# A change to a kernel

A Trainium2 kernel in raw Bass. Each change is traced through the code before it is run; then its result is given, and at the end why.

## The inputs

From the reference program:

~~~python
kernel_name = 'mk_gnn_resnorm_d4_gnn_r64_1b889c'
~~~

The reference program's inputs, by name, type and shape:

~~~text
x: float32 [100000, 64]
src: int32 [50000]
dst: int32 [50000]
edge_attr_32: float32 [50000, 32]
edge_weight: float32 [50000]
L0_gnn_u: float32 [16, 1]
L0_gnn_W1: float32 [97, 128]
L0_gnn_b1: float32 [128]
L0_gnn_W2: float32 [128, 64]
L0_gnn_b2: float32 [64]
L1_gnn_init_weight: float32 [2, 64, 64]
L1_gnn_weight: float32 [1, 2, 64, 64]
L1_gnn_root_weight: float32 [2, 2, 64, 64]
L1_gnn_bias: float32 [2, 2, 64]
L2_gnn_W: float32 [64, 64]
L2_gnn_b: float32 [64]
L3_gnn_weight: float32 [64, 64]
L3_gnn_bias: float32 [64]
~~~

## The kernel

This version passes the check below. Parts that the changes do not touch are left out, as marked.

~~~python
import concourse.bass as bass
from concourse import mybir
from contextlib import ExitStack
F32 = mybir.dt.float32
F16 = mybir.dt.float16
BF16 = mybir.dt.bfloat16
I32 = mybir.dt.int32
ALU = mybir.AluOpType
ACT = mybir.ActivationFunctionType
AX = mybir.AxisListType.X
P = 128
N = 100000
E = 50000
D = 64
A = 32
HID = 128
TB = 4
NB = -(-E // (P * TB))
NB += NB % 2
NT = NB * TB
EP = NT * P
TURNS = NB // 2
QT = NT // 4
LO = 256
# ... lines 25 to 41 stand in the diff
        body(j, False, False)
    body(TURNS - 1, False, True)
def wait(eng, sem, value):
    if not (isinstance(value, int) and value <= 0):
        eng.wait_ge(sem, value)
def hold(eng, sem, value, tick):
    eng.wait_ge(sem, value)
    if not isinstance(value, int):
        eng.sem_inc(tick, 1)
class Chain:
    def __init__(self, eng, sem, per):
        self.eng, self.sem, self.per = eng, sem, per
    def step(self, k):
        self.base, self.n = k * self.per, 0
    def link(self, ins):
        ins.then_inc(self.sem, 1)
        self.n += 1
        self.eng.wait_ge(self.sem, self.base + self.n)
    def close(self):
        for _ in range(self.per - self.n):
            self.eng.sem_inc(self.sem, 1)
        self.n = self.per
class Build:
    def __init__(self, nc, ctx):
        self.nc, self.ctx, self.own = nc, ctx, []
    def sb(self, name, shape, dt, ctx=None):
        return (ctx or self.ctx).enter_context(self.nc.sbuf_tensor(name, shape, dt))
    def ps(self, name, shape, dt, ctx):
        return ctx.enter_context(self.nc.psum_tensor(name, shape, dt))
    def sem(self, name, ctx=None):
        sem = self.nc.alloc_semaphore(name)
        if ctx is not None:
            self.own.append(sem)
        return sem
# ... lines 76 to 80 left out
        return self.nc.dram_tensor(name, shape, F32, kind="Internal").ap()
def setup_phase(b, g, src, dst, w, weights):
    nc = b.nc
    with ExitStack() as c:
# ... lines 85 to 94 left out
        padded = b.sem("padded", c)
# ... lines 96 to 105 left out
        with nc.Block() as block:
            @block.gpsimd
            def _(pool):
# ... lines 109 to 113 left out
                nc.gpsimd.affine_select(out=g.ident[:, :], in_=g.ident[:, :], compare_op=ALU.not_equal, fill=1.0,
                                        base=0, pattern=[[-1, P]], channel_multiplier=1).then_inc(made, 1)
                nc.gpsimd.affine_select(out=g.before[:, :], in_=g.before[:, :], compare_op=ALU.is_gt, fill=0.0,
                                        base=0, pattern=[[1, P]], channel_multiplier=-1).then_inc(made, 1)
                nc.gpsimd.affine_select(out=g.since[:, :], in_=g.since[:, :], compare_op=ALU.is_ge, fill=0.0,
# ... lines 119 to 125 stand in the diff
                        n = min(QT, full - q * QT)
                        sp.dma_start(to[0:n, q, :], a[q * QT * P:(q * QT + n) * P].rearrange("(t p) -> t p", p=P)
                                     ).then_inc(loaded, 16)
                    sp.dma_start(to[full - 3 * QT:full - 3 * QT + 1, 3, 0:rest],
# ... lines 130 to 136 stand in the diff
                         (g.w1u[:, :], W["W1"][3 * A:3 * A + 1, :]), (g.uval[:, :], W["u0"]),
                         (g.b2[:, :], W["b2"].rearrange("(p a) -> p a", p=1).broadcast_to([P, D])),
                         (g.conv_b[:, :], W["bias0"].rearrange("p k o -> p (k o)").broadcast_to([P, 2 * D])),
# ... lines 140 to 150 stand in the diff
            @block.vector
            def _(dve):
                ch = Chain(dve, dv, 0)
                ch.step(0)
# ... lines 155 to 160 stand in the diff
                nc.vector.tensor_copy(g.iota16[:, :], iota_i[:, :])
                nc.vector.tensor_copy(g.pos[:, :], pos_i[:, :])
                dve.wait_ge(loaded, 16 * 15)
                for k in range(2):
                    nc.vector.tensor_copy(rows_f[:, k], rows_i[:, k]).then_inc(cast, 1)
                for k, to in enumerate((g.src, g.dst, g.w)):
# ... lines 167 to 176 left out
                ch.link(nc.vector.tensor_tensor(g.hb[:, :], small[:, 0, 0:1], g.b1[:, :], ALU.add))
                nc.vector.tensor_scalar(hbase[:, :], g.hb[:, :], 0.0, None, ALU.max).then_inc(rows_ready, 1)
                dve.wait_ge(small_done, 2)
                ch.link(nc.vector.memset(g.fill_m[:, :, D:D + 1], 0.0))
                nc.vector.tensor_tensor(g.base[0:1, :], small[0:1, 1, 0:D], g.b2[0:1, :], ALU.add).then_inc(rows_ready, 1)
                dve.wait_ge(small_done, 3)
# ... lines 183 to 194 stand in the diff
                pe.wait_ge(loaded, 16 * 15)
                pe.wait_ge(cast, 2)
                for k in range(3):
                    for q in range(4):
                        last = nc.tensor.transpose(tr[:, k, q * QT:(q + 1) * QT], rows_f[:, k, q, :],
                                                   g.ident[0:QT, 0:QT])
# ... lines 201 to 207 stand in the diff
                nc.tensor.matmul(small[0:1, 1, 0:D], hbase[:, :], g.w2[:, :], start=True, stop=True
                                 ).then_inc(small_done, 1)
# ... lines 210 to 212 left out
def hist_phase(b, g):
    nc = b.nc
    keys = [(g.lo[0], LO, g.first[0]), (g.hi[0], HI, g.first[1]), (g.lo[1], LO, g.first[2]), (g.hi[1], HI, g.first[3])]
    with ExitStack() as c:
# ... lines 217 to 223 left out
        with nc.Block() as block:
            @block.vector
            def _(dve):
                def body(j, first, last):
                    for s in range(2):
                        if not first:
                            dve.wait_ge(hot_used, 2 * j + s - 1)
                        for i in range(TB):
                            for k, (digit, n, _) in enumerate(keys):
                                ins = nc.vector.tensor_scalar(hot[:, s, i, k, 0:n], g.iota16[:, 0:n],
                                                              digit[:, bass.ds((2 * j + s) * TB + i, 1)], None,
                                                              ALU.is_equal)
                        ins.then_inc(hot_ready, 1)
                turns(dve, body)
                ch = Chain(dve, chain, 0)
# ... lines 239 to 246 left out
            def _(pe):
                def body(j, first, last):
                    for s in range(2):
                        wait(pe, hot_ready, 2 * j + s + 1)
                        for i in range(TB):
                            for k, (_, n, _) in enumerate(keys):
                                opens = first and s == 0 and i == 0
                                closes = last and s == 1 and i == TB - 1
                                ins = nc.tensor.matmul(acc[:, k, 0:n], g.ones_b[:, :], hot[:, s, i, k, 0:n],
                                                       start=opens, stop=closes, skip_group_check=True)
                        ins.then_inc(hot_used, 1)
                turns(pe, body)
def radix_phase(b, g, name, rows_in, make, width, digit, buckets, first_pos, out, fill):
    nc = b.nc
    loads_w = 0 if rows_in is None else rows_in.shape[1]
    with ExitStack() as c:
        rows = b.sb(name + "_rows", [P, 2, TB, width], F32, c)
# ... lines 264 to 279 left out
        with nc.Block() as block:
            @block.sync
            def _(sp):
                if rows_in is None:
                    return
                def body(j, first, last):
                    for s in range(2):
# ... lines 287 to 291 left out
                        if last and s == 1 and E < EP and loads_w == A:
                            lo = (NB - 1) * TB * P
                            whole = (E - lo) // P
# ... lines 295 to 326 left out
            def _(dve):
                nc.vector.memset(rows[:, :, :, :], 0.0).then_inc(cleared, 1)
# ... lines 329 to 340 left out
                def body(j, first, last):
                    for s in range(2):
# ... lines 343 to 348 left out
                        if make:
                            ins.then_inc(made, 1)
# ... lines 351 to 377 left out
def tables_phase(b, g, o, rows, cols):
    nc = b.nc
    key_at = 0 if o.name == "S" else 1
    with ExitStack() as c:
# ... lines 382 to 393 left out
        stored = b.sem(o.name + "_stored", c)
        n_loads = 9
        with nc.Block() as block:
            @block.sync
            def _(sp):
# ... lines 399 to 406 left out
                sp.dma_start(nxt[0:P - 1, NT - 1, :], rows[EP - P + 1:EP, cols:cols + 4]).then_inc(loaded, 16)
                hold(sp, rows_ready, 1, g.sp_tick)
                for q in range(4):
                    k = QT if q < 3 else QT - 1
                    sp.dma_start(o.flags[q * QT * P + 1:(q * QT + k) * P + 1].rearrange("(t p) -> t p", p=P),
                                 flag_rows[0:k, q, :]).then_inc(stored, 16)
                sp.dma_start(o.flags[EP - P + 1:EP].rearrange("(t p) -> t p", t=1),
                             flag_rows[QT - 1:QT, 3, 0:P - 1]).then_inc(stored, 16)
                sp.dma_start(o.flags[0:1].rearrange("(t p) -> t p", t=1), zero[:, :]).then_inc(stored, 16)
                hold(sp, stored, 16 * 6, g.sp_tick)
            @block.vector
            def _(dve):
                ch = Chain(dve, ch_sem, 0)
# ... lines 420 to 441 left out
    blk = 2 * j + s
# ... lines 443 to 451 left out
        root = b.sb("deg_root", [P, 2, TB], F32, c)
# ... lines 453 to 456 left out
        stage = b.sb("deg_stage", [P, 2, TB, 2], F32, c)
# ... lines 458 to 464 left out
        root_ready = b.sem("deg_root_ready", c)
        chain = b.sem("deg_chain", c)
        stage_ready = b.sem("deg_stage_ready", c)
# ... lines 468 to 553 left out
def edge_mlp_phase(b, g, o, rows, table):
    nc = b.nc
    with ExitStack() as c:
# ... lines 557 to 564 left out
        stage = b.sb("mlp_stage", [P, 2, TB, D + 1], F32, c)
        root = b.sb("mlp_root", [P, TB], F32, c)
# ... lines 567 to 569 left out
        res = b.ps("mlp_res", [P, 2, 512], F32, c)
# ... lines 571 to 579 left out
        root_ready = b.sem("mlp_root_ready", c)
        stage_ready = b.sem("mlp_stage_ready", c)
# ... lines 582 to 584 left out
        with nc.Block() as block:
# ... lines 586 to 640 left out
            def _(dve):
# ... lines 642 to 646 left out
                def finish(j, s, first):
# ... lines 648 to 658 left out
                    nc.vector.reciprocal(stage[:, s, :, D], root[:, :]).then_inc(stage_ready, 1)
# ... lines 660 to 695 left out
def message_phase(b, g, o, name, table, width, factor_at, weight, out, bias=None, scale_out=False, saved=None):
    nc = b.nc
    with ExitStack() as c:
# ... lines 699 to 705 left out
        stage = b.sb(name + "_stage", [P, 2, TB, D], F32, c)
        scaled = b.sb(name + "_scaled", [P, TB, D], F32, c)
        turned = b.ps(name + "_turned", [D, 2, TB * P], F32, c)
        res = b.ps(name + "_res", [P, 2, 512], F32, c)
# ... lines 710 to 720 left out
        scaled_ready = b.sem(name + "_scaled_ready", c)
        stage_ready = b.sem(name + "_stage_ready", c)
        zeroed = b.sem(name + "_zeroed", c)
        store = saved is not None
        slot_sent = 16 if store else 16 * TB
        with nc.Block() as block:
# ... lines 727 to 766 left out
            def _(act):
                if not store:
                    return
                def body(j, first, last):
                    for s in range(2):
# ... lines 772 to 775 left out
                        act.wait_ge(stage_ready, 2 * j + s + 1)
# ... lines 777 to 783 left out
            def _(pe):
                def body(j, first, last):
                    for s in range(2):
# ... lines 787 to 790 left out
                        for i in range(TB):
                            ins = nc.tensor.transpose(turned[:, s, i * P:(i + 1) * P], msg[:, s, i, :],
                                                      g.ident[:, :])
                        ins.then_inc(turned_ready, 1)
# ... lines 795 to 797 left out
                        for i in range(TB):
                            if weight is None:
                                ins = nc.tensor.transpose(res[:, s, i * D:(i + 1) * D], tot[:, s, i * P:(i + 1) * P],
                                                          g.ident[0:D, 0:D])
                            else:
                                ins = nc.tensor.matmul(res[:, s, i * D:(i + 1) * D], tot[:, s, i * P:(i + 1) * P],
                                                       weight[:, :], start=True, stop=True)
                        ins.then_inc(res_ready, 1)
                turns(pe, body)
            @block.vector
            def _(dve):
# ... lines 809 to 815 left out
                def body(j, first, last):
                    for s in range(2):
                        blk = 2 * j + s
                        at = bass.ds(blk * TB, TB)
# ... lines 820 to 850 left out
                        if scale_out:
                            nc.vector.tensor_tensor(scaled[:, :, :], r, o.root[:, at].unsqueeze(2)
                                                    .broadcast_to([P, TB, D]), ALU.mult).then_inc(scaled_ready, 1)
                            dve.wait_ge(scaled_ready, blk + 1)
                            r = scaled[:, :, :]
                        if bias is None:
                            nc.vector.tensor_copy(stage[:, s], r).then_inc(stage_ready, 1)
                        else:
                            nc.vector.tensor_tensor(stage[:, s], r, bias[:, :].unsqueeze(1).broadcast_to([P, TB, D]),
                                                    ALU.add).then_inc(stage_ready, 1)
                turns(dve, body)
def conv_phase(b, g, o, rows, table, out):
    nc = b.nc
    W2 = 2 * D
    with ExitStack() as c:
# ... lines 866 to 871 left out
        hid = b.sb("conv_hid", [P, TB, W2], F32, c)
        msg = b.sb("conv_msg", [P, 2, TB, W2], F32, c)
# ... lines 874 to 879 stand in the diff
        res = b.ps("conv_res", [P, 2, 512], F32, c)
        flags_in = [b.sem(f"conv_flags_in{s}", c) for s in range(2)]
        aux_in = [b.sem(f"conv_aux_in{s}", c) for s in range(2)]
        x_in = [b.sem(f"conv_x_in{s}", c) for s in range(2)]
# ... lines 884 to 890 left out
        pre_ready = b.sem("conv_pre_ready", c)
# ... lines 892 to 897 left out
        stage_ready = b.sem("conv_stage_ready", c)
        zeroed = b.sem("conv_zeroed", c)
        with nc.Block() as block:
# ... lines 901 to 931 left out
            def _(sp):
                def body(j, first, last):
                    for s in range(2):
# ... lines 935 to 940 left out
                        sp.dma_start(pair[:, s, :, D:W2], r[:, :, 0:D]).then_inc(x_in[s], 16)
# ... lines 942 to 944 left out
            def _(act):
                def body(j, first, last):
                    for s in range(2):
                        blk = 2 * j + s
                        act.wait_ge(pt_ready, blk + 1)
                        if not first:
                            act.wait_ge(pre_ready, blk - 1)
                        nc.scalar.activation(lhs[:, s, :], pt[:, s, :], ACT.Copy).then_inc(lhs_ready, 1)
                turns(act, body)
            @block.tensor
            def _(pe):
                def body(j, first, last):
                    for s in range(2):
# ... lines 958 to 962 left out
                        for i in range(TB):
                            ins = nc.tensor.transpose(pt[:, s, i * P:(i + 1) * P], pair[:, s, i, :], g.ident[:, :])
                        ins.then_inc(pt_ready, 1)
# ... lines 966 to 968 left out
                        for i in range(TB):
                            ins = nc.tensor.matmul(pre[:, s, i * P:(i + 1) * P], lhs[:, s, i * P:(i + 1) * P],
                                                   g.conv0[:, :], start=True, stop=True)
                        ins.then_inc(pre_ready, 1)
# ... lines 973 to 975 left out
                        for i in range(TB):
                            ins = nc.tensor.transpose(turned[:, s, i * P:(i + 1) * P], msg[:, s, i, :],
                                                      g.ident[:, :])
                        ins.then_inc(turned_ready, 1)
# ... lines 980 to 982 left out
                        for i in range(TB):
                            ins = nc.tensor.matmul(res[:, s, i * P:(i + 1) * P], tot[:, s, i * P:(i + 1) * P],
                                                   g.conv1[:, :], start=True, stop=True)
                        ins.then_inc(res_ready, 1)
                turns(pe, body)
            @block.vector
            def _(dve):
# ... lines 990 to 997 left out
                def body(j, first, last):
                    for s in range(2):
                        blk = 2 * j + s
                        at = bass.ds(blk * TB, TB)
# ... lines 1002 to 1009 left out
                        dve.wait_ge(pre_ready, blk + 1)
# ... lines 1011 to 1017 left out
                        nc.vector.scalar_tensor_tensor(msg[:, s], hid[:, :, :], 0.0,
                                                       fac[:, :].unsqueeze(2).broadcast_to([P, TB, W2]),
                                                       ALU.max, ALU.mult).then_inc(msg_ready, 1)
# ... lines 1021 to 1030 left out
                            places(j + 1, s)
                        if not first:
                            dve.wait_ge(sent[s], 16 * TB * j)
# ... lines 1034 to 1118 stand in the diff
                        sp.dma_start(es[0:p, s, 0:n, :], node_rows(extra, k, tail)).then_inc(e_in[s], 16)
                def store(k, s, tail):
                    p, n = sizes(tail)
                    hold(sp, row_ready, k + 1, g.sp_tick)
# ... lines 1123 to 1219 stand in the diff
                        if extra is not None:
                            act.wait_ge(e_in[s], arrived(k, s))
                        for at, which, place, w in aux:
                            ins = nc.scalar.activation(row[0:p, s, 0:n, at:at + w],
# ... lines 1224 to 1251 stand in the diff
    def __init__(self, b, name):
        self.name = name
# ... lines 1254 to 1256 left out
        self.root = b.sb(name + "_root_table", [P, NT], F32)
        self.flags = b.dram(name + "_flags_dram", [EP])
# ... lines 1259 to 1265 stand in the diff
        b = Build(nc, ctx)
        g = Globals()
        g.pool_tick = b.sem("pool_tick")
        g.pe_tick = b.sem("pe_tick")
        g.sp_tick = b.sem("sp_tick")
        g.ident = b.sb("ident", [P, P], F32)
        g.before = b.sb("before", [P, P], BF16)
# ... lines 1273 to 1280 left out
        g.lo = [b.sb(f"lo{k}", [P, NT], F32) for k in range(2)]
        g.hi = [b.sb(f"hi{k}", [P, NT], F32) for k in range(2)]
# ... lines 1283 to 1288 left out
        g.hb = b.sb("hb", [HID, 1], F32)
        g.b2 = b.sb("b2", [P, D], F32)
# ... lines 1291 to 1297 stand in the diff
        g.l3b = b.sb("l3b", [P, D], F32)
        g.base = b.sb("base", [1, D], F32)
# ... lines 1300 to 1306 stand in the diff
        s_half = b.dram("s_half", [EP, SROW])
        s_rows = b.dram("s_rows", [EP, SROW])
        d_half = b.dram("d_half", [EP, DROW])
        d_rows = b.dram("d_rows", [EP, DROW])
        m0 = b.dram("m0", [N, D + 1])
        nd = b.dram("nd", [N, 2])
        x1 = b.dram("x1", [N, R1])
        x1_edges = b.dram("x1_edges", [EP, R1])
        sums1 = b.dram("sums1", [EP + 1, D])
        m1 = b.dram("m1", [N, 2 * D])
# ... lines 1317 to 1319 left out
        m3 = b.dram("m3", [N, D])
        setup_phase(b, g, src, dst, w, {
            "W1": W1, "u0": u[0:1, :], "W2": W2, "b1": b1, "b2": b2, "init": init, "weight": weight, "root": root,
            "bias0": bias[0:1], "bias1": bias[1:2], "l2W": l2W, "l2b": l2b, "l3W": l3W, "l3b": l3b})
        b.clear()
        hist_phase(b, g)
        b.clear()
# ... lines 1327 to 1344 stand in the diff
        b.clear()
        radix_phase(b, g, "s2", s_half, [], SROW, None, HI, g.first[1], s_rows, fill_last)
        b.clear()
        radix_phase(b, g, "d1", None, [(0, g.src), (1, g.dst), (2, g.w), (3, g.hi[1])], DROW,
                    g.lo[1], LO, g.first[2], d_half, fill_m1)
# ... lines 1350 to 1394 left out
~~~

## The check

Each version is built for the chip and then run in the instruction-level simulator with its race detector on. The run must end, and the outputs must be finite and agree with the reference within bounds. A version can fail by a data race, a semaphore race, a deadlock, NaN or inf, wrong values, a read of memory that it has not written, or a refusal by the build. The simulator fills memory that was never written with NaN and refuses most reads of bytes that still belong to an earlier tile. The race detector takes semaphore waits and drains, with what follows from them, as order. Queue order serves between TensorE's matmuls and transposes, except in the row-tile case below; on another engine it does not order a compute instruction's write after an earlier compute instruction's read, whatever the distance. It also counts as data races, when nothing orders them, two engines on one PSUM bank and 32-partition quadrant, reads included; two matmuls from different row tiles of one tiling mode into one bank and quadrant; and two Pool instructions in which different Q7 cores both read or both write the same 16 partitions, the cores being counted from each operand's start partition. A wait on an engine's compute instruction covers its earlier compute instructions. Most reads of SBUF or PSUM bytes last written under another tensor's name are refused, padding included.

## Change 1, to the kernel above

~~~diff
--- before.py
+++ after.py
@@ -25,17 +25,20 @@
 HI = -(-N // LO)
 PADKEY = HI * LO - 1
 BIG = 1 << 20
-ITEMS = 11
-CHUNKS = N // P // ITEMS
+ITEMS = 13
+RING = 4
+CHUNKS = N // P // ITEMS // RING * RING
 PER = CHUNKS * ITEMS
 TAIL = N - P * PER
+TAIL_P = 32
+TAIL_ITEMS = TAIL // TAIL_P
 HUGE = 3.0e38
 EPS = 1e-5
 SROW = A + 4
 DROW = 4
 R1 = D + 3
 R2 = D + 1
-assert PADKEY >= N and CHUNKS % 2 == 1 and TAIL <= 32
+assert PADKEY >= N and TAIL_P * TAIL_ITEMS == TAIL and TAIL_ITEMS <= ITEMS and 16 % RING == 0
 def turns(eng, body):
     body(0, True, False)
     with eng.Fori(1, TURNS - 1) as j:
@@ -119,7 +122,7 @@
                                         base=0, pattern=[[-1, P]], channel_multiplier=1).then_inc(made, 1)
             @block.sync
             def _(sp):
-                hold(sp, padded, 4, g.sp_tick)
+                hold(sp, padded, 5, g.sp_tick)
                 for k, a in ((0, src), (1, dst), (2, w)):
                     to = rows_f[:, 2] if k == 2 else rows_i[:, k]
                     for q in range(4):
@@ -130,7 +133,7 @@
                                  a[full * P:E].rearrange("(t p) -> t p", t=1)).then_inc(loaded, 16)
             @block.scalar
             def _(act):
-                act.wait_ge(padded, 4)
+                act.wait_ge(padded, 5)
                 W = weights
                 loads = [(g.w1[:, :], W["W1"][0:3 * A, :]), (g.w2[:, :], W["W2"]),
                          (g.b1[:, :], W["b1"].rearrange("(p a) -> p a", a=1)),
@@ -140,11 +143,12 @@
                          (g.l2b[:, :], W["l2b"].rearrange("(p a) -> p a", p=1).broadcast_to([P, D])),
                          (g.l3b[:, :], W["l3b"].rearrange("(p a) -> p a", p=1).broadcast_to([P, D])),
                          (w2t[:, :], W["l2W"]), (g.l3w[:, :], W["l3W"]),
-                         (g.root1[D:D + 1, :], W["bias1"].rearrange("p k o -> p (k o)"))]
+                         (g.root1_b[:, :], W["bias1"].rearrange("p k o -> p (k o)").broadcast_to([P, 2 * D]))]
                 for k in range(2):
                     o = slice(k * D, k * D + D)
                     loads += [(g.conv0[0:D, o], W["init"][k]), (g.conv0[D:2 * D, o], W["root"][0, k]),
-                              (g.root1[0:D, o], W["root"][1, k]), (g.conv1[o, o], W["weight"][0, k])]
+                              (g.root1[0:D, o], W["root"][1, k]),
+                              (g.root1[D:2 * D, 2 * D + k * D:3 * D + k * D], W["root"][1, k]), (g.conv1[o, o], W["weight"][0, k])]
                 for to, a in loads:
                     act.dma_start(to, a).then_inc(wloaded, 16)
                 g.n_loads = len(loads)
@@ -155,6 +159,7 @@
                 nc.vector.memset(rows_i[:, :, 3, :], PADKEY).then_inc(padded, 1)
                 nc.vector.memset(rows_f[:, 2, 3, :], 0.0).then_inc(padded, 1)
                 nc.vector.memset(g.conv1[:, :], 0.0).then_inc(padded, 1)
+                nc.vector.memset(g.root1[:, :], 0.0).then_inc(padded, 1)
                 nc.vector.memset(g.ones_f[:, :], 1.0).then_inc(padded, 1)
                 ch.link(nc.vector.memset(g.ones_b[:, :], 1.0))
                 dve.wait_ge(made, 5)
@@ -183,12 +188,12 @@
                 ch.link(nc.vector.tensor_copy(g.base_all[:, :], small[:, 2, 0:D]))
                 ch.link(nc.vector.tensor_copy(g.fill_m[:, :, 0:D],
                                               g.base_all[:, :].unsqueeze(1).broadcast_to([P, ITEMS, D])))
-                ch.link(nc.vector.memset(g.fill_0[:, :], 0.0))
+                ch.link(nc.vector.memset(g.zero_row[:, :], 0.0))
                 ch.link(nc.vector.memset(g.fill_nd[:, :, 0:1], 0.0))
                 ch.link(nc.vector.memset(g.fill_nd[:, :, 1:2], float(EP)))
                 ch.link(nc.vector.tensor_copy(g.l2w[:, :], small[0:D, 3, 0:D]))
-                for to, row in ((g.fill_2, g.l2b), (g.fill_3, g.l3b)):
-                    ch.link(nc.vector.tensor_copy(to[:, :, :], row[:, :].unsqueeze(1).broadcast_to([P, ITEMS, D])))
+                for to, row in ((g.fill_1, g.root1_b), (g.fill_2, g.l2b), (g.fill_3, g.l3b)):
+                    ch.link(nc.vector.tensor_copy(to[:, :, :], row[:, :].unsqueeze(1).broadcast_to(list(to.shape))))
             @block.tensor
             def _(pe):
                 pe.wait_ge(made, 8)
@@ -201,7 +206,7 @@
                     last.then_inc(columns, 1)
                 pe.wait_ge(wloaded, 16 * g.n_loads)
                 nc.tensor.transpose(small[0:D, 3, 0:D], w2t[:, :], g.ident[0:D, 0:D])
-                pe.wait_ge(padded, 4)
+                pe.wait_ge(padded, 5)
                 nc.tensor.matmul(small[:, 0, 0:1], g.w1u[0:1, :], g.uval[0:1, :], start=True, stop=True
                                  ).then_inc(small_done, 1)
                 pe.wait_ge(rows_ready, 1)
@@ -874,6 +879,8 @@
         flags = b.sb("conv_flags", [P, 2, TB * P], F32, c)
         tot = b.sb("conv_tot", [P, 2, TB * P], F32, c)
         stage = b.sb("conv_stage", [P, 2, TB, W2], F32, c)
+        scaled = b.sb("conv_scaled", [P, TB, W2], F32, c)
+        scaled_ready = b.sem("conv_scaled_ready", c)
         pt = b.ps("conv_pt", [P, 2, 512], F32, c)
         pre = b.ps("conv_pre", [P, 2, 512], F32, c)
         turned = b.ps("conv_turned", [P, 2, 512], F32, c)
@@ -1034,85 +1041,98 @@
                         nc.vector.tensor_scalar(put[:, s, :], o.put[:, at], 1.0, None, ALU.mult
                                                 ).then_inc(put_ready, 1)
                         dve.wait_ge(res_ready, blk + 1)
-                        nc.vector.tensor_tensor(stage[:, s], res[:, s, :].rearrange("p (i f) -> p i f", f=W2),
+                        nc.vector.tensor_tensor(scaled[:, :, :], res[:, s, :].rearrange("p (i f) -> p i f", f=W2),
                                                 o.root[:, at].unsqueeze(2).broadcast_to([P, TB, W2]), ALU.mult
-                                                ).then_inc(stage_ready, 1)
+                                                ).then_inc(scaled_ready, 1)
+                        dve.wait_ge(scaled_ready, blk + 1)
+                        nc.vector.tensor_tensor(stage[:, s], scaled[:, :, :], g.root1_b[:, :].unsqueeze(1)
+                                                .broadcast_to([P, TB, W2]), ALU.add).then_inc(stage_ready, 1)
                 turns(dve, body)
-def node_rows(table, k, tail, lo=0, hi=None):
-    hi = table.shape[1] if hi is None else hi
+def node_rows(table, k, tail):
     if tail:
-        return table[P * PER:N, lo:hi].rearrange("(p n) f -> p n f", n=1)
-    return table[0:P * PER, lo:hi].rearrange("(p n) f -> p n f", p=P)[:, bass.ds(k * ITEMS, ITEMS), :]
+        return table[P * PER:N, :].rearrange("(p n) f -> p n f", n=TAIL_ITEMS)
+    return table[0:P * PER, :].rearrange("(p n) f -> p n f", p=P)[:, bass.ds(k * ITEMS, ITEMS), :]
 def arrived(k, s):
-    return 8 * (k - s) + 16
-def chunks(eng, first_half, second_half):
-    first_half(0, 0, False)
-    for k in (1, 2):
-        first_half(k, k % 2, False)
-        second_half(k - 1, (k - 1) % 2, False)
-    with eng.Fori(1, (CHUNKS - 1) // 2) as h:
-        for k in (1, 2):
-            first_half(2 * h + k, k % 2, False)
-            second_half(2 * h + (k - 1), (k - 1) % 2, False)
-    first_half(CHUNKS, CHUNKS % 2, True)
-    second_half(CHUNKS - 1, (CHUNKS - 1) % 2, False)
-    second_half(CHUNKS, CHUNKS % 2, True)
+    return (k - s) * (16 // RING) + 16
+def chunks(eng, *stages):
+    def step(at, slot_of, lowest, highest):
+        for n, stage in enumerate(stages):
+            if stage is not None and lowest <= n <= highest:
+                stage(at(n), slot_of(n), False)
+    for k in range(2 * RING):
+        step(lambda n: k - n, lambda n: (k - n) % RING, 0, k)
+    with eng.Fori(2, CHUNKS // RING) as h:
+        for k in range(RING):
+            step(lambda n: h * RING + (k - n), lambda n: (k - n) % RING, 0, len(stages))
+    for k in range(CHUNKS, CHUNKS + len(stages)):
+        for n, stage in enumerate(stages):
+            if stage is not None and k - n <= CHUNKS:
+                stage(k - n, (k - n) % RING, k - n == CHUNKS)
+def old(k, lag=None):
+    return not isinstance(k, int) or k >= (RING if lag is None else lag)
 def dense_phase(b, g, name, x, msgs, out, extra=None, aux=(), root=False):
     nc = b.nc
     wx, wm, wo = x.shape[1], msgs.shape[1], out.shape[1]
     we = extra.shape[1] if extra is not None else 1
+    pairs = (ITEMS + 1) // 2
     with ExitStack() as c:
-        xs = b.sb(name + "_x", [P, 2, ITEMS, wx], F32, c)
-        ms = b.sb(name + "_m", [P, 2, ITEMS, wm], F32, c)
-        es = b.sb(name + "_e", [P, 2, ITEMS, we], F32, c)
-        pre = b.sb(name + "_pre", [P, 2, ITEMS, D], F32, c)
-        cen = b.sb(name + "_cen", [P, 2, ITEMS, D], F32, c)
-        sq = b.sb(name + "_sq", [P, 2, ITEMS, D], F32, c)
-        row = b.sb(name + "_row", [P, 2, ITEMS, wo], F32, c)
-        stat = b.sb(name + "_stat", [P, 6, 2, ITEMS], F32, c)
+        xs = b.sb(name + "_x", [P, RING, ITEMS, wx], F32, c)
+        ms = b.sb(name + "_m", [P, RING, ITEMS, wm], F32, c)
+        es = b.sb(name + "_e", [P, RING, ITEMS, we], F32, c)
+        pre = b.sb(name + "_pre", [P, RING, ITEMS, D], F32, c)
+        cen = b.sb(name + "_cen", [P, RING, ITEMS, D], F32, c)
+        sq = b.sb(name + "_sq", [P, RING, ITEMS, D], F32, c)
+        row = b.sb(name + "_row", [P, RING, ITEMS, wo], F32, c)
+        stat = b.sb(name + "_stat", [P, 6, RING, ITEMS], F32, c)
         total, neg, total2, var, dev, inv = (stat[:, k] for k in range(6))
-        x_in = [b.sem(f"{name}_x_in{s}", c) for s in range(2)]
-        m_in = [b.sem(f"{name}_m_in{s}", c) for s in range(2)]
-        e_in = [b.sem(f"{name}_e_in{s}", c) for s in range(2)]
+        x_in = [b.sem(f"{name}_x_in{s}", c) for s in range(RING)]
+        m_in = [b.sem(f"{name}_m_in{s}", c) for s in range(RING)]
+        e_in = [b.sem(f"{name}_e_in{s}", c) for s in range(RING)]
         pre_ready = b.sem(name + "_pre_ready", c)
+        total_ready = b.sem(name + "_total_ready", c)
+        neg_ready = b.sem(name + "_neg_ready", c)
         cen_ready = b.sem(name + "_cen_ready", c)
         sq_ready = b.sem(name + "_sq_ready", c)
+        total2_ready = b.sem(name + "_total2_ready", c)
         var_ready = b.sem(name + "_var_ready", c)
         dev_ready = b.sem(name + "_dev_ready", c)
         inv_ready = b.sem(name + "_inv_ready", c)
         aux_ready = b.sem(name + "_aux_ready", c)
         row_ready = b.sem(name + "_row_ready", c)
-        chain_a = b.sem(name + "_chain_a", c)
-        chain_b = b.sem(name + "_chain_b", c)
-        stored = [b.sem(f"{name}_stored{s}", c) for s in range(2)]
+        stored = [b.sem(f"{name}_stored{s}", c) for s in range(RING)]
         if root:
-            xt = b.sb(name + "_xt", [D + 1, 2, ITEMS * P], F32, c)
-            z = b.sb(name + "_z", [P, ITEMS, 2 * D], F32, c)
-            act_z = b.sb(name + "_act_z", [P, ITEMS, 2 * D], F32, c)
-            both = b.sb(name + "_both", [P, ITEMS, D], F32, c)
-            xt_ps = b.ps(name + "_xt_ps", [D, 3 * 512], F32, c)
-            root_ps = b.ps(name + "_root_ps", [P, 3 * 512], F32, c)
+            packed = b.sb(name + "_packed", [P, 2, ITEMS * D], F32, c)
+            packed_ready = b.sem(name + "_packed_ready", c)
+            xt = b.sb(name + "_xt", [P, 2, pairs * P], F32, c)
+            z = b.sb(name + "_z", [P, 2, ITEMS, 2 * D], F32, c)
+            both = b.sb(name + "_both", [P, 2, ITEMS, D], F32, c)
+            xt_ps = b.ps(name + "_xt_ps", [P, 1024], F32, c)
+            root_ps = b.ps(name + "_root_ps", [P, 4 * 512], F32, c)
             xt_ps_ready = b.sem(name + "_xt_ps_ready", c)
             xt_ready = b.sem(name + "_xt_ready", c)
             root_ready = b.sem(name + "_root_ready", c)
             z_ready = b.sem(name + "_z_ready", c)
             act_ready = b.sem(name + "_act_ready", c)
             both_ready = b.sem(name + "_both_ready", c)
-            ones_ready = b.sem(name + "_ones_ready", c)
         def sizes(tail):
-            return (TAIL, 1) if tail else (P, ITEMS)
+            return (TAIL_P, TAIL_ITEMS) if tail else (P, ITEMS)
+        def spans(p, n):
+            whole = n // 2
+            yield 0, whole * p, P
+            if n % 2:
+                yield whole * p, (whole + 1) * p, D
         with nc.Block() as block:
             @block.sync
             def _(sp):
                 def load(k, s, tail):
                     p, n = sizes(tail)
-                    if not isinstance(k, int) or k >= 2:
-                        hold(sp, pre_ready, k - 1, g.sp_tick)
+                    if old(k):
+                        hold(sp, pre_ready, k - RING + 1, g.sp_tick)
                         if aux:
-                            hold(sp, aux_ready, k - 1, g.sp_tick)
+                            hold(sp, aux_ready, k - RING + 1, g.sp_tick)
                         if root:
-                            hold(sp, xt_ps_ready, k - 1, g.sp_tick)
-                            hold(sp, z_ready, k - 1, g.sp_tick)
+                            hold(sp, packed_ready, k - RING + 1, g.sp_tick)
+                            hold(sp, z_ready, k - RING + 1, g.sp_tick)
                     sp.dma_start(xs[0:p, s, 0:n, :], node_rows(x, k, tail)).then_inc(x_in[s], 16)
                     sp.dma_start(ms[0:p, s, 0:n, :], node_rows(msgs, k, tail)).then_inc(m_in[s], 16)
                     if extra is not None:
@@ -1123,97 +1143,111 @@
                     if aux:
                         hold(sp, aux_ready, k + 1, g.sp_tick)
                     sp.dma_start(node_rows(out, k, tail), row[0:p, s, 0:n, :]).then_inc(stored[s], 16)
-                chunks(sp, load, store)
-                for s in range(2):
-                    hold(sp, stored[s], 16 * (CHUNKS + 1) // 2, g.sp_tick)
+                chunks(sp, load, None, None, store)
+                for s in range(RING):
+                    sp.wait_ge(stored[s], 16 * (CHUNKS // RING + (s == CHUNKS % RING)))
             @block.gpsimd
             def _(pool):
                 def sums(k, s, tail):
                     p, n = sizes(tail)
                     hold(pool, x_in[s], arrived(k, s), g.pool_tick)
                     if root:
+                        t = s % 2
                         hold(pool, act_ready, k + 1, g.pool_tick)
-                        nc.gpsimd.tensor_tensor(both[0:p, 0:n], act_z[0:p, 0:n, 0:D], act_z[0:p, 0:n, D:2 * D],
+                        nc.gpsimd.tensor_tensor(both[0:p, t, 0:n], z[0:p, t, 0:n, 0:D], z[0:p, t, 0:n, D:2 * D],
                                                 ALU.add).then_inc(both_ready, 1)
                         hold(pool, both_ready, k + 1, g.pool_tick)
-                        m = both[0:p, 0:n]
+                        m = both[0:p, t, 0:n]
                     else:
                         hold(pool, m_in[s], arrived(k, s), g.pool_tick)
                         m = ms[0:p, s, 0:n, 0:D]
-                    if not isinstance(k, int) or k >= 2:
-                        hold(pool, cen_ready, k - 1, g.pool_tick)
+                    if old(k):
+                        hold(pool, cen_ready, k - RING + 1, g.pool_tick)
                     nc.gpsimd.tensor_tensor(pre[0:p, s, 0:n], xs[0:p, s, 0:n, 0:D], m, ALU.add
                                             ).then_inc(pre_ready, 1)
                 def rows(k, s, tail):
                     p, n = sizes(tail)
                     hold(pool, inv_ready, k + 1, g.pool_tick)
-                    if not isinstance(k, int) or k >= 2:
+                    if old(k):
                         hold(pool, stored[s], arrived(k, s) - 16, g.pool_tick)
                     nc.gpsimd.tensor_tensor(row[0:p, s, 0:n, 0:D], cen[0:p, s, 0:n],
                                             inv[0:p, s, 0:n].unsqueeze(2).broadcast_to([p, n, D]), ALU.mult
                                             ).then_inc(row_ready, 1)
-                chunks(pool, sums, rows)
+                chunks(pool, sums, None, None, rows)
             @block.vector
             def _(dve):
-                a, bb = Chain(dve, chain_a, 2), Chain(dve, chain_b, 1)
-                if root:
-                    nc.vector.memset(xt[D:D + 1, :, :], 1.0).then_inc(ones_ready, 1)
+                def root_sum(k, s, tail):
+                    p, n = sizes(tail)
+                    t = s % 2
+                    dve.wait_ge(root_ready, k + 1)
+                    dve.wait_ge(m_in[s], arrived(k, s))
+                    if old(k, 2):
+                        dve.wait_ge(both_ready, k - 1)
+                    nc.vector.tensor_tensor(z[0:p, t, 0:n], root_ps[0:p, 0:n * 2 * D]
+                                            .rearrange("p (n f) -> p n f", f=2 * D), ms[0:p, s, 0:n], ALU.add
+                                            ).then_inc(z_ready, 1)
                 def center(k, s, tail):
                     p, n = sizes(tail)
-                    a.step(k)
-                    if root:
-                        dve.wait_ge(root_ready, k + 1)
-                        dve.wait_ge(m_in[s], arrived(k, s))
-                        if not (isinstance(k, int) and k == 0):
-                            dve.wait_ge(act_ready, k)
-                        nc.vector.tensor_tensor(z[0:p, 0:n], root_ps[0:p, 0:n * 2 * D]
-                                                .rearrange("p (n f) -> p n f", f=2 * D), ms[0:p, s, 0:n], ALU.add
-                                                ).then_inc(z_ready, 1)
                     dve.wait_ge(pre_ready, k + 1)
-                    a.link(nc.vector.reduce_sum(total[0:p, s, 0:n], pre[0:p, s, 0:n], axis=AX))
-                    a.link(nc.vector.tensor_scalar(neg[0:p, s, 0:n], total[0:p, s, 0:n], -1.0 / D, None, ALU.mult))
-                    if not isinstance(k, int) or k >= 2:
-                        dve.wait_ge(row_ready, k - 1)
-                        dve.wait_ge(sq_ready, k - 1)
+                    nc.vector.reduce_sum(total[0:p, s, 0:n], pre[0:p, s, 0:n], axis=AX).then_inc(total_ready, 1)
+                    dve.wait_ge(total_ready, k + 1)
+                    nc.vector.tensor_scalar(neg[0:p, s, 0:n], total[0:p, s, 0:n], -1.0 / D, None, ALU.mult
+                                            ).then_inc(neg_ready, 1)
+                    dve.wait_ge(neg_ready, k + 1)
+                    if old(k):
+                        dve.wait_ge(row_ready, k - RING + 1)
+                        dve.wait_ge(sq_ready, k - RING + 1)
                     nc.vector.tensor_tensor(cen[0:p, s, 0:n], pre[0:p, s, 0:n],
                                             neg[0:p, s, 0:n].unsqueeze(2).broadcast_to([p, n, D]), ALU.add
                                             ).then_inc(cen_ready, 1)
-                def scale(k, s, tail):
+                def variance(k, s, tail):
                     p, n = sizes(tail)
-                    bb.step(k)
                     dve.wait_ge(sq_ready, k + 1)
-                    bb.link(nc.vector.reduce_sum(total2[0:p, s, 0:n], sq[0:p, s, 0:n], axis=AX))
+                    nc.vector.reduce_sum(total2[0:p, s, 0:n], sq[0:p, s, 0:n], axis=AX).then_inc(total2_ready, 1)
+                    dve.wait_ge(total2_ready, k + 1)
                     nc.vector.tensor_scalar(var[0:p, s, 0:n], total2[0:p, s, 0:n], 1.0 / D, EPS, ALU.mult, ALU.add
                                             ).then_inc(var_ready, 1)
+                def inverse(k, s, tail):
+                    p, n = sizes(tail)
                     dve.wait_ge(dev_ready, k + 1)
+                    if old(k):
+                        dve.wait_ge(row_ready, k - RING + 1)
                     nc.vector.reciprocal(inv[0:p, s, 0:n], dev[0:p, s, 0:n]).then_inc(inv_ready, 1)
-                chunks(dve, center, scale)
+                if root:
+                    chunks(dve, root_sum, center, variance, inverse)
+                else:
+                    chunks(dve, center, variance, inverse)
             @block.scalar
             def _(act):
+                def turned_rows(k, s, tail):
+                    p, n = sizes(tail)
+                    t = s % 2
+                    act.wait_ge(xt_ps_ready, k + 1)
+                    if old(k, 2):
+                        act.wait_ge(root_ready, k - 1)
+                    for lo, hi, rows in spans(p, n):
+                        ins = nc.scalar.activation(xt[0:rows, t, lo:hi], xt_ps[0:rows, lo:hi], ACT.Copy)
+                    ins.then_inc(xt_ready, 1)
+                def pack(k, s, tail):
+                    p, n = sizes(tail)
+                    act.wait_ge(x_in[s], arrived(k, s))
+                    if old(k, 2):
+                        act.wait_ge(xt_ps_ready, k - 1)
+                    nc.scalar.activation(packed[0:p, s % 2, 0:n * D].rearrange("p (n f) -> p n f", f=D),
+                                         xs[0:p, s, 0:n, 0:D], ACT.Copy).then_inc(packed_ready, 1)
+                def relu(k, s, tail):
+                    p, n = sizes(tail)
+                    act.wait_ge(z_ready, k + 1)
+                    nc.scalar.activation(z[0:p, s % 2, 0:n], z[0:p, s % 2, 0:n], ACT.Relu, scale=0.5
+                                         ).then_inc(act_ready, 1)
                 def square(k, s, tail):
                     p, n = sizes(tail)
-                    if root:
-                        act.wait_ge(xt_ps_ready, k + 1)
-                        if not isinstance(k, int) or k >= 2:
-                            act.wait_ge(root_ready, k - 1)
-                        w = ITEMS * P if not tail else P
-                        cols = w if not tail else TAIL
-                        nc.scalar.activation(xt[0:D, s, 0:cols], xt_ps[:, 0:cols], ACT.Copy).then_inc(xt_ready, 1)
-                        act.wait_ge(z_ready, k + 1)
-                        if not (isinstance(k, int) and k == 0):
-                            act.wait_ge(both_ready, k)
-                        nc.scalar.activation(act_z[0:p, 0:n], z[0:p, 0:n], ACT.Relu, scale=0.5
-                                             ).then_inc(act_ready, 1)
                     act.wait_ge(cen_ready, k + 1)
-                    if not isinstance(k, int) or k >= 2:
-                        act.wait_ge(inv_ready, k - 1)
+                    if old(k):
+                        act.wait_ge(total2_ready, k - RING + 1)
                     nc.scalar.activation(sq[0:p, s, 0:n], cen[0:p, s, 0:n], ACT.Square).then_inc(sq_ready, 1)
-                def deviation(k, s, tail):
-                    p, n = sizes(tail)
-                    act.wait_ge(var_ready, k + 1)
-                    nc.scalar.activation(dev[0:p, s, 0:n], var[0:p, s, 0:n], ACT.Sqrt).then_inc(dev_ready, 1)
                     if aux:
-                        if not isinstance(k, int) or k >= 2:
+                        if old(k):
                             act.wait_ge(stored[s], arrived(k, s) - 16)
                         act.wait_ge(x_in[s], arrived(k, s))
                         act.wait_ge(m_in[s], arrived(k, s))
@@ -1224,28 +1258,47 @@
                                                        {"x": xs, "m": ms, "e": es}[which][0:p, s, 0:n, place:place + w],
                                                        ACT.Copy)
                         ins.then_inc(aux_ready, 1)
-                chunks(act, square, deviation)
+                def deviation(k, s, tail):
+                    p, n = sizes(tail)
+                    act.wait_ge(var_ready, k + 1)
+                    if old(k):
+                        act.wait_ge(inv_ready, k - RING + 1)
+                    nc.scalar.activation(dev[0:p, s, 0:n], var[0:p, s, 0:n], ACT.Sqrt).then_inc(dev_ready, 1)
+                if root:
+                    def turned_and_relu(k, s, tail):
+                        turned_rows(k, s, tail)
+                        relu(k, s, tail)
+                    chunks(act, pack, turned_and_relu, square, deviation)
+                else:
+                    chunks(act, square, deviation)
             if root:
                 @block.tensor
                 def _(pe):
-                    pe.wait_ge(ones_ready, 1)
-                    def products(k, s, tail):
+                    def turn(k, s, tail):
                         p, n = sizes(tail)
-                        hold(pe, x_in[s], arrived(k, s), g.pe_tick)
-                        if not (isinstance(k, int) and k == 0):
+                        hold(pe, packed_ready, k + 1, g.pe_tick)
+                        if old(k, 1):
                             hold(pe, xt_ready, k, g.pe_tick)
-                        for i in range(n):
-                            ins = nc.tensor.transpose(xt_ps[:, i * p:(i + 1) * p], xs[0:p, s, i, 0:D],
-                                                      g.ident[0:p, 0:p])
+                        for i in range(0, n, 2):
+                            m = min(2, n - i)
+                            ins = nc.tensor.transpose(xt_ps[0:m * D, i // 2 * p:(i // 2 + 1) * p],
+                                                      packed[0:p, s % 2, i * D:(i + m) * D], g.ident[0:p, 0:p])
                         ins.then_inc(xt_ps_ready, 1)
+                    def product(k, s, tail):
+                        p, n = sizes(tail)
                         hold(pe, xt_ready, k + 1, g.pe_tick)
-                        if not (isinstance(k, int) and k == 0):
+                        if old(k, 1):
                             hold(pe, z_ready, k, g.pe_tick)
-                        for i in range(n):
-                            ins = nc.tensor.matmul(root_ps[0:p, i * 2 * D:(i + 1) * 2 * D],
-                                                   xt[:, s, i * p:(i + 1) * p], g.root1[:, :], start=True, stop=True)
+                        for i in range(0, n, 2):
+                            m = min(2, n - i)
+                            ins = nc.tensor.matmul(root_ps[0:p, i * 2 * D:(i + m) * 2 * D],
+                                                   xt[0:m * D, s % 2, i // 2 * p:(i // 2 + 1) * p],
+                                                   g.root1[0:m * D, 0:m * 2 * D], start=True, stop=True)
                         ins.then_inc(root_ready, 1)
-                    chunks(pe, products, lambda k, s, tail: None)
+                    def turn_and_product(k, s, tail):
+                        turn(k, s, tail)
+                        product(k, s, tail)
+                    chunks(pe, turn_and_product)
 class Globals:
     pass
 class Order:
@@ -1259,7 +1312,7 @@
 def fill_table(act, table, tile, done):
     with act.Fori(0, CHUNKS) as k:
         act.dma_start(node_rows(table, k, False), tile).then_inc(done, 16)
-    act.dma_start(node_rows(table, CHUNKS, True), tile[0:TAIL, 0:1, :]).then_inc(done, 16)
+    act.dma_start(node_rows(table, CHUNKS, True), tile[0:TAIL_P, 0:TAIL_ITEMS, :]).then_inc(done, 16)
     act.wait_ge(done, 16 * (CHUNKS + 1))
 def build(nc, x, src, dst, attr, w, u, W1, b1, W2, b2, init, weight, root, bias, l2W, l2b, l3W, l3b, out):
     with ExitStack() as ctx:
@@ -1291,7 +1344,8 @@
         g.conv0 = b.sb("conv0", [2 * D, 2 * D], F32)
         g.conv1 = b.sb("conv1", [2 * D, 2 * D], F32)
         g.conv_b = b.sb("conv_b", [P, 2 * D], F32)
-        g.root1 = b.sb("root1", [D + 1, 2 * D], F32)
+        g.root1 = b.sb("root1", [2 * D, 4 * D], F32)
+        g.root1_b = b.sb("root1_b", [P, 2 * D], F32)
         g.l2w = b.sb("l2w", [D, D], F32)
         g.l2b = b.sb("l2b", [P, D], F32)
         g.l3w = b.sb("l3w", [D, D], F32)
@@ -1300,7 +1354,8 @@
         g.base_all = b.sb("base_all", [P, D], F32)
         g.fill_m = b.sb("fill_m", [P, ITEMS, D + 1], F32)
         g.fill_nd = b.sb("fill_nd", [P, ITEMS, 2], F32)
-        g.fill_0 = b.sb("fill_0", [P, ITEMS * 2 * D], F32)
+        g.fill_1 = b.sb("fill_1", [P, ITEMS, 2 * D], F32)
+        g.zero_row = b.sb("zero_row", [1, D], F32)
         g.fill_2 = b.sb("fill_2", [P, ITEMS, D], F32)
         g.fill_3 = b.sb("fill_3", [P, ITEMS, D], F32)
         order_d, order_s = Order(b, "D"), Order(b, "S")
@@ -1327,18 +1382,18 @@
         def fill_sums(act, done):
             fill_table(act, m0, g.fill_m[:, :, :], done)
         def fill_last(act, done):
-            act.dma_start(sums1[EP:EP + 1, :], g.fill_0[0:1, 0:D]).then_inc(done, 16)
-            act.dma_start(nd[P * PER:N, :], g.fill_nd[0:TAIL, 0, :]).then_inc(done, 16)
+            act.dma_start(sums1[EP:EP + 1, :], g.zero_row[:, :]).then_inc(done, 16)
+            act.dma_start(node_rows(nd, CHUNKS, True), g.fill_nd[0:TAIL_P, 0:TAIL_ITEMS, :]).then_inc(done, 16)
             with act.Fori(0, CHUNKS) as k:
                 act.dma_start(node_rows(nd, k, False), g.fill_nd[:, :, :]).then_inc(done, 16)
             act.wait_ge(done, 16 * (CHUNKS + 2))
         def fill_m1(act, done):
-            fill_table(act, m1, g.fill_0[:, :].rearrange("p (n f) -> p n f", f=2 * D), done)
+            fill_table(act, m1, g.fill_1[:, :, :], done)
         def fill_m23(act, done):
             fill_table(act, m2, g.fill_2[:, :, :], done)
             with act.Fori(0, CHUNKS) as k:
                 act.dma_start(node_rows(m3, k, False), g.fill_3[:, :, :]).then_inc(done, 16)
-            act.dma_start(node_rows(m3, CHUNKS, True), g.fill_3[0:TAIL, 0:1, :]).then_inc(done, 16)
+            act.dma_start(node_rows(m3, CHUNKS, True), g.fill_3[0:TAIL_P, 0:TAIL_ITEMS, :]).then_inc(done, 16)
             act.wait_ge(done, 32 * (CHUNKS + 1))
         radix_phase(b, g, "s1", attr, [(A, g.src), (A + 1, g.dst), (A + 2, g.w), (A + 3, g.hi[0])], SROW,
                     g.lo[0], LO, g.first[0], s_half, fill_sums)
~~~

### Trace

1. Inventory, in diff order.
- Constants: ITEMS 13, RING 4, CHUNKS, PER, TAIL, TAIL_P, TAIL_ITEMS.
- Setup: `padded` target 5, `root1_b` broadcast load, `root1` block-diagonal loads and memset, `fill_1`, `zero_row`.
- Conv phase: `scaled`, `scaled_ready`, bias added into `stage`.
- `node_rows`, `arrived`, `chunks` rewritten, `old` added.
- `dense_phase`: ring of 4 slots, new semaphores for `total`, `neg` and `total2`, `packed`, `xt`, two-slot `z` and `both`, `xt_ps` of 2 banks, `root_ps` of 4 banks.
- SP, Pool, DVE, ACT and PE stages redistributed.
- Fill tables and global tensors resized.

2. Constants. 100000//128 = 781, 781//13 = 60, so CHUNKS = 60 and PER = 780. TAIL = 100000 - 99840 = 160 = 32*5, and 5 <= 13. The assert holds.

3. Setup. Do five instructions increment `padded`? `rows_i`, `rows_f`, `conv1`, `root1` and `ones_f` do, and every changed wait asks for 5. The zeroing of `root1` therefore precedes its DMAs. Rows 0:64 fill columns 0:128, rows 64:128 fill columns 128:256, and the rest is zero. The block-diagonal matrix is right.

4. Bias. It leaves the ones row of `xt` and enters m1 twice: through `fill_1` for rows without messages, and through the `ALU.add` in conv for the rest. The sum fed to the relu is unchanged. `scaled` is rewritten every block. Its earlier reader is the `stage` instruction of the previous block. The chain `msg_ready`, PE, `res_ready` should lie between them, but the PE's wait lines are left out. No fault is shown there.

5. `chunks` indices. The prologue runs steps 0..7, the loop h = 2..14 gives steps 8..59, and the epilogue starts at 60. Stage n handles chunk k-n, and its slot is (k-n)%4, equal to the chunk mod 4. `arrived(4,0)` = 32 and `arrived(60,0)` = 256. Final waits: slot 0 has 16 stores, 256; the others 15, 240. These match.

6. PSUM. `xt_ps` takes 7*128 = 896 of 1024 columns, four blocks in one bank and three in the next. `root_ps` takes 13*128 = 1664 of 2048, each pair's 256 columns inside one bank. Six banks of eight. The Trainium skill's PSUM page limits a matmul output to one bank, which holds. In the tail, p = 32 and n = 5: `spans` gives 0..64 on 128 rows and 64..96 on 64 rows, exactly what the transposes write.

7. Non-root dense schedule. Can it block? SP step k does `load(k)`, `store(k-3)`. Pool step k does `sums(k)`, `rows(k-3)`. `sums(k)` needs only loads and `cen_ready` of chunk k-4. `rows(0)` needs `inverse(0)` (DVE step 2), which needs `deviation(0)` (ACT step 1), behind `square(1)`, behind `center(1)`, behind `sums(1)`. With `sums(3)` free to run after `load(3)`, nothing returns to the store. That schedule moves.

8. Root dense schedule. The per-engine order from `chunks` is:
- SP: `load(k)`, `store(k-3)`.
- Pool: `sums(k)`, `rows(k-3)`.
- DVE: `root_sum(k)`, `center(k-1)`, `variance(k-2)`, `inverse(k-3)`.
- ACT: `pack(k)`, `turned_and_relu(k-1)`, `square(k-2)`, `deviation(k-3)`.
- PE: `turn(k)`, `product(k)`.

Here `sums` has an added wait, `hold(pool, act_ready, k + 1, g.pool_tick)`. Which ACT step supplies it? `relu(k)` is in stage 1, so ACT step k+1, behind `pack(k+1)`.

9. First trips. Step 0: SP loads chunk 0, ACT packs it, PE turns it and waits for `xt_ready` 1. ACT step 1 first does `pack(1)`, which needs `load(1)`; SP issues that freely. Then the relu of chunk 0 runs and Pool's `sums(0)` passes. Chunks 1 and 2 go the same way, since SP has no store in steps 0 to 2.

10. Step 3, taken by wait:
- Pool is at `sums(3)`, asking `act_ready` >= 4, with `rows(0)` after it in program order.
- `act_ready` 4 comes from `relu(3)`, in ACT step 4. Ahead of it is `pack(4)`, with `act.wait_ge(x_in[s], arrived(k, s))`: `x_in[0]` >= 32.
- `x_in[0]` reaches 32 only through `load(4)`, the first item of SP step 4.
- SP step 3 is `load(3)` then `store(0)`, and the store begins `hold(sp, row_ready, k + 1, g.sp_tick)`: `row_ready` >= 1.
- `row_ready` is incremented only by `rows`, first by `rows(0)`, which sits behind `sums(3)` on Pool.

Does the prologue include `store(0)` in step 3? `lowest <= n <= highest` with n = 3, highest = 3: yes. `rows(0)` likewise. `store(0)` precedes `load(4)` on SP.

11. Can any link be met otherwise? `x_in[0]` gets 16 from `load(0)` and nothing else before `load(4)`. In ACT step 4, `pack` is stage 0 and is issued before stage 1. The relu increment has one source. Each wait stalls its own engine's stream, so the circle Pool `sums(3)`, ACT `pack(4)`, SP `store(0)`, Pool `rows(0)` never opens. It does not depend on timings.

12. Remaining places. Slot reuse: `pack(k)` waits `xt_ps_ready` k-1, `turn(k)` waits `xt_ready` k, `product(k)` waits `z_ready` k, and `root_sum` waits `both_ready` k-1. All two-slot buffers are covered. `var`, `dev`, `inv` and `total2` each have a reader's wait before reuse. No race stands out ahead of the circle.

13. Weighing. The call with `root=True` is among the omitted lines, but `root1` and the 2*D-wide m1 exist only for it. Setup, conv and the non-root phase trace cleanly; the root phase stops at chunk 3 on every schedule. The forecast is a deadlock in that phase.

Verdict before the run: it deadlocks (chance of passing: 3 in 100).

### Result

The version deadlocked.

~~~text
DeadlockException: Deadlock detected!
simulate(): machine quiescent with 8 timeline(s) still parked — deadlock:
  Core 0: PL waits for ACT, ACT waits for SP, SP waits for PL.
  The program has branches, so an instruction said to be still to come may never run.
  Core 0: PL is stuck at I-5527 (TensorTensor, kernel.py:1157): l1_act_ready (Sem135) is 3 and must be >= 4. ACT I-5990 (Activation, kernel.py:1241) would add 1, but comes 5 instructions after I-5983, where ACT is stuck; 9 more instructions would add to it.
  Core 0: ACT is stuck at I-5983 (EventSemaphore, just before kernel.py:1236): l1_x_in0 (Sem103) is 16 and must be >= 32. SP I-5311 (DMACopy, kernel.py:1136) would add 16, but comes 4 instructions after I-5305, where SP is stuck; 2 more instructions would add to it.
  Core 0: SP is stuck at I-5305 (EventSemaphore, just before kernel.py:1145): l1_row_ready (Sem125) is 0 and must be >= 1. PL I-5531 (TensorTensor, kernel.py:1173) would add 1, but comes 2 instructions after I-5527, where PL is stuck; 12 more instructions would add to it.
  Core 0: PE is stuck at I-6274 (EventSemaphore, just before kernel.py:1294): l1_xt_ready (Sem132) is 3 and must be >= 4. ACT I-5988 (Activation, kernel.py:1229) would add 1, but comes 4 instructions after I-5983, where ACT is stuck; 9 more instructions would add to it.
  Core 0: DVE is stuck at I-5704 (EventSemaphore, just before kernel.py:1186): l1_root_ready (Sem133) is 3 and must be >= 4. PE I-6281 (Matmult, kernel.py:1294) would add 1, bu
~~~

## Trying a fix

Step 10 found it: Pool holds at l1_act_ready 3 of 4, ACT at l1_x_in0 16 of 32, SP at l1_row_ready 0 of 1. The repair must issue load(4) before store(0); delaying sums alone leaves inverse(0) behind root_sum(3), which also needs load(4).

~~~diff
--- before.py
+++ after.py
@@ -1144,5 +1144,5 @@
                         hold(sp, aux_ready, k + 1, g.sp_tick)
                     sp.dma_start(node_rows(out, k, tail), row[0:p, s, 0:n, :]).then_inc(stored[s], 16)
-                chunks(sp, load, None, None, store)
+                chunks(sp, load, None, None, None, store)
                 for s in range(RING):
                     sp.wait_ge(stored[s], 16 * (CHUNKS // RING + (s == CHUNKS % RING)))
~~~

SP now issues load(k) before store(k-4). load(4) needs only chunk 0's early readers, so pack(4), relu(3), sums(3) and rows(0) follow, then store(0). The epilogue grows with the stage count and stores chunk 60 at step 64; slots and final counts stay. rows(4) still waits for store(0), which SP issues before load(5). A later fault that the deadlock hid is the main remaining risk, and a modest one. Chance of passing: 87 in 100.

The patched version passed the check.

The run confirms that `load(4)` issued ahead of `store(0)` opens the circle; the patched version was not run on a chip. The patch cures the fault and keeps the pipeline split. The "must" written before the run was too strong: with `turned_and_relu(3)` issued ahead of `pack(4)` on ACT, `sums(3)`, `root_sum(3)` and so `rows(0)` would no longer need `load(4)`, and the circle would open too (traced, not run). The patch places each store one SP step later, without root too, where step 7 found no circle. Making the extra stage depend on `root` would spare that phase. The new order was not tested for each phase alone.

## Why change 1 failed

A wait stalls its engine's whole stream, so a circle closes when each needed increment stands behind another stalled wait. Code and message both show this. In the earlier kernel the relu sat in ACT's first half for the same chunk, so `sums(1)` needed no load after `load(1)`, which was issued before `store(0)`. The Trainium skill's hang page lists an unsatisfiable set of waits as a hang cause, so a chip would hang too (not run).

The trace in hindsight. Steps 8 to 11 decided it, and they hold. The `act_ready` wait in step 8 is added only against the phase without root; the diff leaves that line as it was and moves the relu that feeds it. Recounted: CHUNKS 60, a tail of 160 as 32 times 5, loop steps 8 to 59, store totals 256 and 240, six PSUM banks. Step 4 rested on left-out PE waits for the reuse of `scaled`; the patched version keeps that code and passes, which settles the doubt for the simulator only. The pass bears out the slot reuse in step 12 too, again for the simulator only. Step 7 traced the non-root phase with its store at stage 3; the failing run got through the non-root `l0` and stopped in `l1`, and the patched version has the store at stage 4 there too.

To carry over. When a change splits work into pipeline stages over several in-order engines, write out each engine's stage order and check that no wait stands ahead, on its own engine, of an instruction that the awaited increment needs through the other engines. Here a store stood ahead of a load that the store's own producer needed, through the prefetching stage `pack`.
